# A change to a kernel

A Trainium2 kernel in raw Bass. Each change is traced through the code before it is run; then its result is given, and at the end why.

## The kernel

This version passes the check below. Parts that the changes do not touch are left out, as marked.

~~~python
from contextlib import ExitStack
import numpy as np
import concourse.bass as bass
from concourse import mybir
F32 = mybir.dt.float32
I32 = mybir.dt.int32
U32 = mybir.dt.uint32
BF16 = mybir.dt.bfloat16
F32R = mybir.dt.float32r
ALU = mybir.AluOpType
ACT = mybir.ActivationFunctionType
AX = mybir.AxisListType.X
P = 128
# ... lines 14 to 41 left out
        self.sem, self.n = sem, 0
    def then(self, inst):
        inst.then_inc(self.sem, 1)
        self.n += 1
        return self.n
    def hold(self, e):
        if self.n:
            e.wait_ge(self.sem, self.n)
class Sig:
    def __init__(self, sem, base):
        self.sem, self.base = sem, base
    def __call__(self, v):
        return self.sem, self.base + v
def past(e, sig, v):
    if v > 0:
        e.wait_ge(sig.sem, sig.base + v)
def done(inst, sig, when=True):
    if when:
        inst.then_inc(sig.sem, 1)
class Region:
    def __init__(self, ap, width_):
        self.ap, self.w, self.at = ap, width_, 0
# ... lines 64 to 70 left out
def views(tile, spec, at=0):
# ... lines 72 to 78 left out
def sems(k, kind, **totals):
    out = {}
    for n, total in totals.items():
        key = f"{kind}_{n}"
        if key not in k.counted:
            k.counted[key] = [k.ctx.enter_context(k.nc.semaphore(key)), 0]
        sem, base = k.counted[key]
        out[n] = Sig(sem, base)
        k.counted[key][1] = base + total
    return out
def setup(nc, ctx, dram, out):
# ... lines 90 to 92 left out
    sem = lambda n: ctx.enter_context(nc.semaphore(n))
    one = lambda n: Sig(sem(n), 0)
    k.cd, k.cp, k.ca, k.cq = (Chain(sem(f"s_{n}")) for n in ("dve", "pe", "act", "pool"))
# ... lines 96 to 106 left out
    k.C_tile = sb("C", width(CONST))
    k.C = views(k.C_tile, CONST)
    k.modT = sb("modT", 4 * 96)
    k.gbbc = sb("gbbc", 2048)
# ... lines 111 to 120 left out
    k.bank = [ctx.enter_context(nc.psum_tensor(f"ps{i}", [P, 512], F32)) for i in range(8)]
# ... lines 122 to 125 left out
def transpose(k, e, out, in_):
    return e.transpose(out, in_, k.C["ident"])
# ... lines 128 to 139 left out
    r.at = width(MODS)
# ... lines 141 to 154 left out
def modulation_dve(k, m, e):
# ... lines 156 to 165 left out
    for l in range(4):
        e.wait_ge(*k.s_mmm(l + 1))
        c.then(e.tensor_copy(k.modT[:, 96 * l:96 * l + 96], k.bank[l][:, 0:96]))
    v = k.modT[:, :].rearrange("p (l h j b) -> p (l h) j b", h=2, j=3, l=4)
# ... lines 170 to 176 left out
    c.then(e.scalar_tensor_tensor(out=b, in0=g, scalar=-1.0, in1=g, op0=ALU.mult, op1=ALU.max))
# ... lines 178 to 181 left out
def gate_rows_plan(k, l, no):
    g = K()
    g.l, g.no = l, no
    g.col = k.modT[:, 96 * l + 80:96 * l + 96]
    return g
def gate_rows_pe(k, g, e):
    for h in range(4):
        past(e, k.s_rows, 4 * g.no + h - 1)
        for j in range(4):
            b = 4 * h + j
            done(e.matmul(k.bank[7 - h % 2][:, 128 * j:128 * j + 128], g.col[:, b:b + 1].broadcast_to([P, 128]),
                          k.C["ident"], start=True, stop=True), k.s_row, j == 3)
def gate_rows_act(k, g, e):
    for h in range(4):
        e.wait_ge(*k.s_row(4 * g.no + h + 1))
        e.activation(k.gbbc[:, 512 * h:512 * h + 512], k.bank[7 - h % 2][:, :], ACT.Copy).then_inc(k.s_rows.sem, 1)
# ... lines 198 to 205 left out
    region.at = n0
# ... lines 207 to 231 left out
def layernorm_act(k, n, e):
    e.wait_ge(*k.s_var(n.th + 1))
    e.activation(n.v1, n.v1, ACT.Sqrt, bias=0.0, scale=1.0).then_inc(k.s_std.sem, 1)
    for b in range(NB):
        c = b // 2
        e.wait_ge(*k.s_turned(32 * n.no + 4 * c + 4))
        e.activation(k.HT[:, b * 256:(b + 1) * 256], k.bank[c % 4][:, (b % 2) * 256:(b % 2) * 256 + 256], ACT.Identity,
                     scale=k.modT[:, n.s_c + 16 + b:n.s_c + 17 + b],
                     bias=k.modT[:, n.s_c + b:n.s_c + b + 1]).then_inc(k.s_h.sem, 1)
ROOTS = 3
def group_root_dve(k, n, e, B, part):
    c, at = k.cd, slice(4 * B, 4 * B + 4)
# ... lines 244 to 268 left out
def group_out_act(k, n, e, B, bank):
    e.wait_ge(*k.s_turned(32 * n.no + 4 * B + 4))
    for b in (2 * B, 2 * B + 1):
        e.activation(k.HT[:, b * 256:(b + 1) * 256], bank[:, (b % 2) * 256:(b % 2) * 256 + 256], ACT.Identity,
                     scale=k.modT[:, n.s_c + 16 + b:n.s_c + 17 + b],
                     bias=k.modT[:, n.s_c + b:n.s_c + b + 1]).then_inc(k.s_h.sem, 1)
def attention_plan(k, l, no, w, t_w):
# ... lines 276 to 278 left out
    a.scale = a.d ** -0.5
    a.groups, a.units = NB * a.nG, 2 * NB * a.nG
    R, G, W = Region(k.T, TW), Region(k.gbbc, 2048), Region(k.W3, width(SM))
# ... lines 282 to 301 left out
    a.s = sems(k, "a", zero=2, part=4, keys=a.groups // 2, early=u, half=3 * u, merged=2 * u, masked=3 * u, shift=u, sshift=u, exps=u, sexp=u, inv=u, norm=2 * u, turn=2 * u,
# ... lines 303 to 308 left out
        at = lambda lag: i - lag if 0 <= i - lag < a.units else None
# ... lines 310 to 387 left out
    for i, at, odd, ahead, n in attention_rounds(a):
# ... lines 389 to 411 left out
def attention_dve(k, a, e):
    s, w, c_ = a.s, a.w, k.cd
# ... lines 414 to 416 left out
    e.scalar_tensor_tensor(out=a.isold, in0=k.C["ident"], scalar=-NEG, in1=k.C["mwin"][:, 0:128], op0=ALU.mult,
                           op1=ALU.add).then_inc(s["part"].sem, 1)
    e.tensor_tensor(a.isnew, k.C["ident"], k.C["tri"], ALU.add).then_inc(s["part"].sem, 1)
# ... lines 420 to 425 left out
    def project(step, n):
# ... lines 427 to 433 left out
        else:
# ... lines 435 to 438 left out
            bv = w["bv"][:, 64 * g:64 * g + 128].unsqueeze(1).broadcast_to([P, 2, 128])
# ... lines 440 to 444 left out
    old = k.C["mwin"][:, 0:128].unsqueeze(1).broadcast_to([P, 2, 128])
    def merge(i, bank):
        tiles = a.Sb[bank].rearrange("p (h t w) -> p t h w", h=2, t=2)
        e.wait_ge(*s["half"](3 * i + (1 if bank == 1 else 3)))
        e.copy_predicated(tiles[:, 0], old.bitcast(I32), tiles[:, 1]).then_inc(s["merged"].sem, 1)
    def mask(i, bank):
        sm, mx = a.Sm[i % 2], a.mxs[i % 4]
        e.wait_ge(*(s["half"](3 * i + 3) if bank == 2 else s["merged"](2 * i + 2 - bank)))
        for x in range(4 if bank == 2 else 2):
            if bank == 2:
                at, src, m, col = 512 + 128 * x, a.Sb[2][:, 128 * x:128 * x + 128], k.C["mwin"][:, 128:256], x
            else:
                h = 2 * bank + x
                at, src, m, col = 128 * h, a.Sb[bank][:, 256 * x:256 * x + 128], k.C["mcaus"][:, 0:128], 4 + h
            done(e.tensor_tensor_reduce(sm[:, at:at + 128], src, m, 1.0, -3.0e38, ALU.add, ALU.max, mx[:, col:col + 1]),
                 s["masked"], x == (3 if bank == 2 else 1))
    both = lambda ap: ap.rearrange("p (t h) -> p t h", t=2)
    def parted(t):
# ... lines 463 to 466 left out
        for j, is_ in enumerate((a.isold, a.isnew)):
            e.copy_predicated(a.PT[t % 2][:, 512 * j:512 * j + 512].rearrange("p (h w) -> p h w", h=4),
                              is_.unsqueeze(1).broadcast_to([P, 4, 128]).bitcast(I32),
                              a.Tb[0].rearrange("p (h w) -> p h w", h=4)).then_inc(s["odd"].sem, 1)
    def shift(i):
        ng, tk = a.ngs[i % 4], a.tks[i % 4]
        q0 = 8 * (i // 2 % a.nG) + 4 * (i % 2)
        over = lambda ap: ap[:, q0:q0 + 4].unsqueeze(1).broadcast_to([P, 2, 4])
# ... lines 475 to 493 left out
    for i, at, odd, ahead, n in attention_rounds(a):
        here = at(0) is not None
        last = n is not None and n % a.nG == a.nG - 1
        if here:
            past(e, s["exps"], i - 1)
            past(e, s["shift"], i - 3)
            merge(i, 1)
            merge(i, 0)
# ... lines 502 to 519 left out
        else:
            if last:
                b = n // a.nG
                ga = k.modT[:, 96 * a.l + 32 + b:96 * a.l + 33 + b]
# ... lines 524 to 528 left out
def attention_act(k, a, e):
# ... lines 530 to 546 left out
    def turned(i):
# ... lines 548 to 551 left out
        e.activation(a.PT[i % 2][:, 1024:1536], a.Tb[1][:, :], ACT.Copy, bias=0.0, scale=1.0).then_inc(s["even"].sem, 1)
    def outputs(v):
# ... lines 554 to 558 left out
        e.activation(a.oT[m % 2].rearrange("p (s a t q) -> p s t a q", s=2, a=2, t=2)[:, s4],
                     a.Ob[:, :].rearrange("p (t a q) -> p t a q", t=2, a=2), ACT.Copy, bias=0.0,
                     scale=1.0).then_inc(s["o"].sem, 1)
    project(0)
    for i, at, odd, ahead, n in attention_rounds(a):
# ... lines 564 to 570 left out
        if not odd:
            if ahead is not None:
                project(ahead)
            turned(t)
# ... lines 575 to 579 left out
        if odd:
            turned(t)
def attention_pool(k, a, e):
# ... lines 583 to 587 left out
    for i in range(a.units):
        e.wait_ge(*s["inv"](i + 1))
        for at, c in ((0, 4), (512, 0)):
            pr = a.Pr[i % 4][:, at:at + 512].rearrange("p (h t) -> p h t", h=4)
            e.tensor_tensor(pr, pr, a.rins[i % 4][:, c:c + 4].unsqueeze(2).broadcast_to([P, 4, 128]),
# ... lines 593 to 595 left out
def heads_plan(k, l, no, causal, w, t_w, norm):
    a = K()
    a.l, a.no, a.causal, a.w, a.t_w, a.norm = l, no, causal, w, t_w, norm
    a.scale = 8 ** -0.5
# ... lines 600 to 602 left out
    R, G = Region(k.T, TW), Region(k.gbbc, 2048)
# ... lines 604 to 620 left out
    a.s = sems(k, "h", side=n, free0=(n + 1) // 2, free1=n // 2, far=4 * a.slots, near=4 * a.slots, max=4 * a.slots,
# ... lines 622 to 782 left out
def heads_enter_dve(k, a, e):
    s, w, c_ = a.s, a.w, k.cd
    e.wait_ge(*a.t_w)
    c_.then(e.tensor_reduce(a.msel, k.C["ident"].rearrange("p (g x t) -> p x g t", g=4, t=2)[:, 0:4, :, :],
# ... lines 787 to 790 left out
    turned = k.C["ident"].rearrange("p (g c d) -> p c g d", g=2, c=2)
    for c in range(2):
        for i in range(2):
            c_.then(e.tensor_copy(a.rows[c][i][:, 16 * i:16 * i + 16].rearrange("p (g d) -> p g d", g=2),
                                  turned[:, c, :, 0:8]))
    c_.then(e.tensor_scalar(a.bga, k.modT[:, 96 * a.l + 32:96 * a.l + 48], w["bo"], None, ALU.mult))
    c_.hold(e)
    for c in range(4):
        done(e.tensor_scalar(a.pick[:, 128 * c:128 * c + 128], k.C["ones"], a.msel[:, c:c + 1], -1.0, ALU.mult, ALU.mult),
             s["ready"], c == 3)
def heads_dve(k, a, e, steps):
    s, w, c_ = a.s, a.w, k.cd
    filled = lambda step, n: s["side"](a.uses[step, n] + 1)
    e.wait_ge(*s["ready"](5))
    for step, n in steps:
# ... lines 806 to 814 left out
        elif step in ("near0", "near1"):
            b, c = divmod(n, 4)
            mx = a.mx[b % 2].rearrange("p (q g c) -> p q g c", q=2, g=4)
            for p in range(2):
                g = 2 * int(step[4]) + p
                e.wait_ge(*s["near"](4 * n + g + 1))
                if a.causal:
                    past(e, s["max"], 4 * n + g - 1)
                    e.tensor_tensor_reduce(a.junk[p][:, 0:128], a.near[p][:, 0:128], k.C["mcaus"][:, 128:256], 1.0,
                                           -3.0e38, ALU.add, ALU.max, mx[:, 0, g, c:c + 1])
                    e.tensor_tensor_reduce(a.junk[p][:, 128:384], a.near[p][:, 128:384], k.C["mcaus"], 1.0, -3.0e38, ALU.add,
# ... lines 826 to 829 left out
        elif step in PARTS and not a.causal:
# ... lines 831 to 833 left out
            bias = w[f"b{step[0]}3"][:, 2 * j:2 * j + 2].unsqueeze(2).broadcast_to([P, 2, 256])
# ... lines 835 to 865 left out
        elif step in ("nat0", "nat1"):
            qt = int(step[3])
            o3 = a.oN[n % 2][:, 128 * qt:128 * qt + 128].rearrange("p (h w) -> p h w", w=8)
# ... lines 869 to 874 left out
            e.tensor_tensor(o3, n3[:, :, 0:8], a.rin[qt].unsqueeze(2).broadcast_to([P, 16, 8]),
# ... lines 876 to 887 left out
def heads_act(k, a, e, steps):
# ... lines 889 to 891 left out
    for step, n in steps:
# ... lines 893 to 904 left out
        elif step == "lat":
# ... lines 906 to 908 left out
            e.activation(a.lats[n % 2][0:96, :], o[0:96, 0:256], ACT.Copy, bias=0.0, scale=1.0).then_inc(free.sem, 1)
        elif step in PARTS:
# ... lines 911 to 913 left out
            sign, mask = k.C["split"][:, at:at + 1], k.C["split"][:, at + 1:at + 2]
            past(e, s["far"], 8 * (2 * n + j - 4))
            if a.causal:
                past(e, s["low"], m - 1)
                o, free = heads_filled(a, e, step, n)
                e.activation(a.whole[m % 2], o[:, :], ACT.Copy, bias=0.0, scale=mask)
                e.activation(dst, o[:, :], ACT.Copy, bias=0.0, scale=sign).then_inc(free.sem, 1)
            else:
                e.wait_ge(*heads_taken(a, step, n))
                e.activation(dst, a.whole[m % 2], ACT.Copy, bias=0.0, scale=sign)
                e.activation(a.whole[m % 2], a.whole[m % 2], ACT.Copy, bias=0.0, scale=mask).then_inc(s["high"].sem, 1)
        elif step == "mt":
            past(e, s["far"], 16 * (n - 1))
            o, free = heads_filled(a, e, step, n)
            e.activation(a.mT[n % 2], o[:, 0:256], ACT.Copy, bias=0.0, scale=1.0).then_inc(free.sem, 1)
        elif step == "out":
# ... lines 930 to 934 left out
            e.activation(a.yT[n % 2], o[:, 0:256], ACT.Identity, bias=a.bga[:, n:n + 1],
                         scale=k.modT[:, 96 * a.l + 32 + n:96 * a.l + 33 + n]).then_inc(free.sem, 1)
        elif step == "back":
# ... lines 938 to 940 left out
            e.activation(a.oc[n % 2], o[:, 0:256], ACT.Copy, bias=0.0, scale=1.0).then_inc(free.sem, 1)
# ... lines 942 to 967 left out
def bc(ap, n):
    return ap.unsqueeze(len(ap.shape)).broadcast_to(list(ap.shape) + [n])
def rank(c, q, vals, n, C, out):
    C4 = C.rearrange("p (t e j) -> p t e j", e=n, j=n)
    for e in range(n):
        if e:
            c.then(q.tensor_tensor(C4[:, :, e, 0:e], vals[:, :, 0:e], vals[:, :, e:e + 1].broadcast_to([P, NT, e]),
                                   ALU.is_ge))
        c.then(q.tensor_tensor(C4[:, :, e, e:n], vals[:, :, e:n], vals[:, :, e:e + 1].broadcast_to([P, NT, n - e]),
# ... lines 977 to 990 left out
def gate_groups_plan(k, f, r, big):
# ... lines 992 to 994 left out
    f.C = big.get(4096).bitcast(BF16)
    f.one, f.row, f.later = [r.get(64).bitcast(BF16) for _ in range(2)], r.get(64).bitcast(BF16), r.get(256).bitcast(BF16)
    r.at = n0
    f.ranks = k.bank[4]
def gate_groups_pool(k, f, e):
    e.wait_ge(*k.s_aggr(32 * f.no + 32))
    for one, by in zip(f.one, (1.0, -1.0)):
        e.tensor_scalar(one, k.C["ident"], by, None, ALU.mult).then_inc(f.s["ready"].sem, 1)
# ... lines 1003 to 1008 left out
def gate_ranks_pe(k, f, e, js):
    o = f.ranks
    for j in js:
# ... lines 1012 to 1016 left out
        e.matmul(o[:, 32 * j + 32:512], f.one[0], f.C[:, 512 * j + 32 * j + 32:512 * j + 512], start=False, stop=False)
        x = j + 1
        done(e.matmul(o[:, 0:32 * x].rearrange("p (e t) -> p e t", t=32), f.one[1],
                      f.C[:, 0:512 * x].rearrange("p (e c t) -> p e c t", c=16, t=32)[:, :, x], start=False,
                      stop=(x == 15)), f.s["ranked"], x == 15)
def gate_groups_dve(k, f, q, between):
    c, l, w = k.cd, f.l, f.w
    s, m, g, gr, x_, wt, den, C = f.g
# ... lines 1025 to 1032 left out
    if l == 0:
        gb = w["gb"].unsqueeze(1).broadcast_to([P, NT, 16])
# ... lines 1035 to 1048 left out
    rank(c, q, g3, 4, C, gr3)
# ... lines 1050 to 1061 left out
    for j in range(15):
        x = 32 * j + 32
        q.tensor_tensor(f.C[:, 512 * j + x:512 * j + 512].rearrange("p (e t) -> p e t", t=NT),
                        m[:, x - 32:x].unsqueeze(1).broadcast_to([P, 15 - j, NT]),
# ... lines 1066 to 1068 left out
    c.then(q.scalar_tensor_tensor(out=wt, in0=f.ranks[:, :], scalar=4.0, in1=m, op0=ALU.is_lt, op1=ALU.mult))
# ... lines 1070 to 1080 left out
def fold_plan(k, l, no, gate, t_w, r):
# ... lines 1082 to 1086 left out
    r.at = 1024
# ... lines 1088 to 1091 left out
    f.acc, f.turn, f.turned = (k.bank[4], k.bank[5]), k.bank[6], k.bank[7]
    f.w2 = f.w["w2"].rearrange("p (x r d) -> p x r d", x=8, r=2)
    f.crow = k.crow
    f.s = sems(k, "f", logits=1, gexp=1, comb=1, ready=19, beats=15, ranked=1, gated=72, lifted=72, silu=72, hidden=72,
# ... lines 1096 to 1100 left out
def fold_rows(k, f, e):
# ... lines 1102 to 1105 left out
    for B in range(8):
        e.wait_ge(*f.d_co[B % 2](16 * (B // 2 + 1)))
        for x in range(8):
            u = 8 * B + x
            past(e, f.s["scaled"], u - 2)
            for r in range(2):
                e.dma_start(f.cB[u % 3][64 * r:64 * r + 64, :],
                            f.crow[2 * x + r:2 * x + r + 1, 512 * B:512 * B + 512].broadcast_to([64, 512])).then_inc(
# ... lines 1114 to 1119 left out
    B, x = divmod(u - FOLD_LAG, 9)
    return (B + 1,) if x == 2 and 1 <= B < 7 else ()
def fold_pe(k, f, e):
# ... lines 1123 to 1125 left out
    for u in range(72 + FOLD_LAG):
# ... lines 1127 to 1129 left out
        if u < 72:
# ... lines 1131 to 1135 left out
            e.matmul(k.bank[2 * (u % 2)][:, :], w1, x, start=True, stop=True).then_inc(s["gated"].sem, 1)
# ... lines 1137 to 1146 left out
        if d >= 0:
            B, x_e = divmod(d, 9)
            hh = f.h[d % len(f.h)]
            if x_e == 7 and B:
                past(e, k.s_h, (16 * f.norm.no + 2 * B - 2) if B > 1 else 0)
                group_turn_pe(k, f.norm, e, B - 1, f.turned)
# ... lines 1153 to 1166 left out
def fold_act(k, f, e):
# ... lines 1168 to 1170 left out
    for u in range(72 + FOLD_LAG):
        if u < 72:
            e.wait_ge(*s["gated"](u + 1))
            past(e, s["hidden"], u - 1)
            e.activation(f.sg[u % 2], k.bank[2 * (u % 2)][:, :], ACT.Silu, bias=0.0, scale=1.0).then_inc(s["silu"].sem, 1)
        for g in fold_turns(u):
# ... lines 1177 to 1179 left out
            e.activation(f.cT[g % 2][0:16, :], f.turn[0:16, :], ACT.Copy, bias=0.0,
                         scale=1.0).then_inc(s["ct"].sem, 1)
        B, x_e = divmod(u - FOLD_LAG, 9)
        if x_e == 8 and B >= 1:
            group_out_act(k, f.norm, e, B - 1, f.turned)
# ... lines 1185 to 1187 left out
def fold_dve(k, f, e):
    s, c_ = f.s, k.cd
# ... lines 1190 to 1195 left out
        B, x_e = divmod(u, 9)
# ... lines 1197 to 1203 left out
    def end(B):
        rows = lambda ap: ap.rearrange("p (b t d) -> p b t d", b=2, t=2)
        g = k.gbbc[:, 256 * B:256 * B + 256].rearrange("p (b d) -> p b d", b=2).unsqueeze(2).broadcast_to([P, 2, 2, 128])
# ... lines 1207 to 1227 left out
        B, x_e = divmod(u - FOLD_LAG, 9)
        if B and x_e == 0:
            end(B - 1)
        elif B and x_e in (2, 3, 4):
            group_root_dve(k, f.norm, e, B - 1, x_e - 2)
        elif B and x_e in (5, 6):
# ... lines 1234 to 1242 left out
def moe_plan(k, l, no, gate, t_w, r):
# ... lines 1244 to 1254 left out
    f.s = sems(k, "f", logits=1, gexp=1, comb=1, ready=19, beats=15, ranked=1, gated=u, lifted=u, silu=u, hidden=u, half=8,
# ... lines 1256 to 1261 left out
    B, x = divmod(u - MOE_LAG, 16)
    return (B + 1,) if x == 4 and 0 <= B < 7 else ()
def moe_pe(k, f, e):
    s, w, l, E = f.s, f.w, f.l, f.E
    for sem, v in f.ends:
        e.wait_ge(sem, v)
    for u in range(8 * E + MOE_LAG):
# ... lines 1269 to 1271 left out
        if u < 8 * E:
# ... lines 1273 to 1276 left out
            e.matmul(k.bank[2 * (u % 2)][:, :], w1, x, start=True, stop=True).then_inc(s["gated"].sem, 1)
# ... lines 1278 to 1313 left out
def moe_act(k, f, e):
# ... lines 1315 to 1317 left out
    for sem, v in f.ends:
        e.wait_ge(sem, v)
    for u in range(8 * E + MOE_LAG):
        x_e = u % E
        if u < 8 * E:
            e.wait_ge(*s["gated"](u + 1))
# ... lines 1324 to 1326 left out
        for g in moe_turns(u):
            e.wait_ge(*s["ctp"](g + 1))
            e.activation(f.cT[0:16, 512 * g:512 * g + 512], f.turn[0:16, :], ACT.Copy, bias=0.0,
                         scale=1.0).then_inc(s["ct"].sem, 1)
        B, x_e = divmod(u - MOE_LAG, E)
# ... lines 1332 to 1336 left out
def moe_dve(k, f, e):
    s, w, l, E, c_ = f.s, f.w, f.l, f.E, k.cd
    for sem, v in f.ends:
        e.wait_ge(sem, v)
    def hidden(u):
# ... lines 1342 to 1345 left out
        e.scalar_tensor_tensor(out=f.h[u % len(f.h)], in0=k.bank[2 * (u % 2) + 1][:, :], scalar=w["b3"][:, x_e:x_e + 1],
# ... lines 1347 to 1351 left out
    at = [None] * 4
# ... lines 1353 to 1358 left out
        B, x_e = divmod(d, E)
# ... lines 1360 to 1387 left out
def moe_pool(k, f, e):
# ... lines 1389 to 1391 left out
    for B in range(8):
# ... lines 1393 to 1397 left out
        for hb in range(2):
            b = 2 * B + hb
            g = k.gbbc[:, 128 * b:128 * b + 128].unsqueeze(1).broadcast_to([P, 2, 128])
# ... lines 1401 to 1409 left out
def pick_plan(k, l, no, gate, t_w, r):
# ... lines 1411 to 1414 left out
    f.S, f.Y, f.A, f.E0 = r.many(4, 256)
# ... lines 1416 to 1434 left out
    f.s = sems(k, "f", logits=1, gexp=1, gated=16, lifted=16, silu=16, hidden=16, down=8)
    f.s |= sems(k, "p", asked=COUNTS + 4, answered=COUNTS + 4, shifted=1, numbers=1, numbered=1, turned=16, taken=16, split=1,
# ... lines 1437 to 1442 left out
def pick_rows(k, f, e):
    e.wait_ge(*k.s_rows(4 * f.gate.no + 4))
    for j in range(2):
        e.dma_start(f.hrow.rearrange("(b t p) d -> p b t d", t=2, p=128)[:, :, j, 128:256],
                    k.gbbc[:, :].rearrange("p (b d) -> p b d", d=128)).then_inc(f.d_row, 16)
# ... lines 1448 to 1450 left out
def pick_back(k, f, e, g):
    past(e, f.s["taken"], g - 3)
    for j in range(4):
        i = 4 * g + j
        done(transpose(k, e, k.bank[g % 4][:, 128 * j:128 * j + 128], k.HT[:, 128 * i:128 * i + 128]), f.s["turned"], j == 3)
def pick_pe(k, f, e):
    s, w, banks = f.s, f.w, (k.bank[5], k.bank[6])
    for sem, v in f.ends:
        e.wait_ge(sem, v)
    e.wait_ge(*k.s_rows(4 * f.gate.no + 4))
    e.matmul(k.bank[7][:, 0:128], k.C["ones"], k.C["tri"], start=True, stop=True)
    e.matmul(k.bank[7][:, 128:256], k.C["tri"], k.C["ones"], start=True, stop=True).then_inc(s["numbers"].sem, 1)
# ... lines 1463 to 1467 left out
    e.matmul(banks[1][:, 0:8], k.C["ones"][0:8, :], f.top[0:8, :], start=True, stop=True).then_inc(s["answered"].sem, 1)
    pick_back(k, f, e, 2)
    pick_back(k, f, e, 3)
    for n in range(COUNTS):
        e.wait_ge(*s["asked"](n + 3))
        e.matmul(banks[n % 2][:, 0:8], k.C["ones"], f.c8, start=True, stop=True).then_inc(s["answered"].sem, 1)
# ... lines 1474 to 1476 left out
    e.matmul(banks[0][:, :], k.C["tri"], f.two, start=True, stop=True)
    e.matmul(banks[1][:, :], k.C["ones"], f.two, start=True, stop=True).then_inc(s["answered"].sem, 1)
# ... lines 1479 to 1481 left out
    for i in range(NT):
# ... lines 1483 to 1487 left out
        if i == 8:
            e.wait_ge(*s["asked"](COUNTS + 4))
            e.matmul(k.bank[6][:, 0:8], k.C["ones"], f.c8, start=True, stop=True).then_inc(s["answered"].sem, 1)
    e.wait_ge(*s["place"](1))
    for x in range(8):
        e.wait_ge(f.d_in[x % 3], 64 * (x // 3 + 1))
        past(e, s["taken"], x + 7)
        for j in range(4):
            done(transpose(k, e, k.bank[6 + x % 2][:, 128 * j:128 * j + 128], f.xg[x % 3][:, 256 * j:256 * j + 128]),
                 s["turned"], j == 3)
        e.wait_ge(*s["taken"](x + 9))
        for u in (2 * x, 2 * x + 1):
            past(e, s["silu"], u - 1)
            e.matmul(k.bank[2 * (u % 2)][:, :], w["w1"][:, 128 * u:128 * u + 128], f.xT[x % 2], start=True,
                     stop=True).then_inc(s["gated"].sem, 1)
# ... lines 1503 to 1513 left out
def pick_act(k, f, e):
    s = f.s
    gate_rows_act(k, f.gate, e)
    for sem, v in f.ends:
        e.wait_ge(sem, v)
    def back(g):
        e.wait_ge(*s["turned"](g + 1))
        e.activation(f.hx[:, 512 * g:512 * g + 512], k.bank[g % 4][:, :], ACT.Copy, bias=0.0,
# ... lines 1522 to 1524 left out
    e.activation(f.nlo.rearrange("p (n e) -> p n e", e=8), bc(number, 8), ACT.Copy, bias=0.0, scale=1.0)
    e.activation(f.nhi.rearrange("p (n e) -> p n e", e=8), bc(number[:, 0:4], 8), ACT.Copy, bias=0.0, scale=1.0)
    e.activation(f.ntile.rearrange("p (n e) -> p n e", e=32), bc(number[:, 0:32], 32), ACT.Copy, bias=0.0, scale=128.0)
    e.activation(f.own, k.bank[7][:, 128:129], ACT.Copy, bias=0.0, scale=1.0).then_inc(s["numbered"].sem, 1)
# ... lines 1529 to 1534 left out
    for x in range(8):
        e.wait_ge(*s["turned"](x + 9))
        past(e, s["lifted"], 2 * x - 2)
        e.activation(f.xT[x % 2], k.bank[6 + x % 2][:, :], ACT.Copy, bias=0.0, scale=1.0).then_inc(s["taken"].sem, 1)
        for u in (2 * x, 2 * x + 1):
            e.wait_ge(*s["gated"](u + 1))
# ... lines 1541 to 1543 left out
def pick_dve(k, f, q):
    c_, s, banks = k.cd, f.s, (k.bank[5], k.bank[6])
    S, Y, A, E0 = f.S, f.Y, f.A, f.E0
    sg, kk, t, cd, pr, thr, mx, need, c8 = f.sg, f.kk, f.t, f.cd, f.pr, f.thr, f.mx, f.need, f.c8
    e_t = lambda ap: ap.rearrange("p (t e) -> p e t", e=8)
    over = lambda ap: ap.unsqueeze(1).broadcast_to([P, NT, 8])
    for sem, v in f.ends:
# ... lines 1551 to 1558 left out
    q.tensor_scalar(f.top[0:8, 0:8], k.C["ident"][0:8, 0:8], thr[0:8, 0:1], None, ALU.mult).then_inc(s["asked"].sem, 1)
# ... lines 1560 to 1611 left out
    B = f.slot
# ... lines 1613 to 1621 left out
    c_.then(q.scalar_tensor_tensor(out=Y, in0=Y, scalar=1.0, in1=B, op0=ALU.add, op1=ALU.mult))
# ... lines 1623 to 1633 left out
    at = lambda ap: ap.rearrange("p (t h e) -> p t h e", h=4, e=8)
    each = lambda ap: v3(ap, 8).unsqueeze(2).broadcast_to([P, NT, 4, 8])
    c_.then(q.tensor_tensor(at(f.is_hi), v3(f.nhi, 8).unsqueeze(1).broadcast_to([P, NT, 4, 8]), each(f.hi), ALU.is_equal))
# ... lines 1637 to 1646 left out
    for i in range(NT):
        past(q, s["found"], i - 7)
        q.tensor_tensor(v3(f.is_lo[i % 8], 8), v3(f.nlo, 8),
                        f.lo[:, 8 * i:8 * i + 8].unsqueeze(1).broadcast_to([P, 128, 8]),
# ... lines 1651 to 1685 left out
def pick_pool(k, f, e):
    s, cp = f.s, k.cq
# ... lines 1688 to 1690 left out
    for v in range(3):
        cp.then(e.tensor_copy(f.parts[v], src))
        cp.hold(e)
        if v < 2:
            cp.then(e.tensor_copy(back, f.parts[v]))
            cp.hold(e)
            cp.then(e.tensor_tensor(r, src, back, ALU.subtract))
            cp.hold(e)
# ... lines 1699 to 1722 left out
def soft_plan(k, no, *t_w):
    f = K()
    f.no, f.w, f.t_w = no, views(k.W1, L1F), t_w
    r, rg = Region(k.T, TW), Region(k.gbbc, 2048)
    f.mxn = rg.get(1024)
    f.yt = r.get(2048)
# ... lines 1729 to 1732 left out
    f.E = r.many(2, 2048) + [f.yt, k.W2[:, 4096:6144]]
    f.bias, f.eighths = k.QK[0:16, 0:2048], k.QK[0:16, 2048:2176]
    r.at = n1
# ... lines 1736 to 1739 left out
    r.at = n1
    f.ET = [r.get(8192), f.w["ew"]]
    rw.at = 0
    f.dl, f.mT = rw.many(2, 512), rw.get(512)
    f.mb, f.yo, f.all = rw.many(2, 512), rw.many(2, 512), rw.many(2, 512)
    f.s1 = sems(k, "soft", turned=8, htok_a=4, htok_d=4, bias_a=1, bias_d=1, logits=4 * NT, taken=4 * NT, max=NT, slot=NT,
                shift=NT, exps=NT, inv=NT, soft=NT, gather=NT)
    f.s2 = sems(k, "soft", xt=1, turned=4, stats=1, std=1, norm=1, tanh=1, back=4, copied=4, y=4, yt=4)
    f.s3 = sems(k, "soft", turned=8, mT=8, sel=8, mb=8, logits=128, shift=128, exps=128, added=8, total=8, inv=16, soft=128,
                comb=128, gate=8, x=8)
    f.s3["yt"] = sems(k, "s3", yt=8)["yt"]
# ... lines 1751 to 1753 left out
    for sem, v in f.t_w:
        e.wait_ge(sem, v)
def soft_pe(k, f, e):
    s, w, bank = f.s1, f.w, k.bank
    soft_enter(k, f, e)
    for g in range(8):
        past(e, s["htok_a"] if g % 2 else s["htok_d"], g // 2 - 1)
        for j in range(4):
            i = 4 * g + j
            done(transpose(k, e, bank[g % 4][:, 128 * j:128 * j + 128], k.HT[:, 128 * i:128 * i + 128]), s["turned"],
# ... lines 1764 to 1782 left out
    s = f.s2
    e.wait_ge(*s["xt"](1))
    for t in range(16):
        done(transpose(k, e, bank[t // 4][:, 128 * (t % 4):128 * (t % 4) + 128], f.xt[:, 128 * t:128 * t + 128]),
             s["turned"], t % 4 == 3)
# ... lines 1788 to 1800 left out
    e.wait_ge(*f.s2["yt"](4))
    def most(B):
        past(e, s["mb"], B)
        past(e, s["x"], B - 2)
        for j in range(4):
            i = 4 * B + j
            done(transpose(k, e, turn[0:32, 128 * j:128 * j + 128], f.mxn[:, 32 * i:32 * i + 32]), s["turned"], j == 3)
    def spread(B):
        e.wait_ge(*s["mT"](B + 1))
        e.matmul(turn[:, :], k.C["sel32"][0:32, :], f.mT[0:32, :], start=True, stop=True).then_inc(s["sel"].sem, 1)
    most(0)
    spread(0)
    for n in range(SOFT_STEPS):
        B, t = divmod(n, 16)
# ... lines 1815 to 1818 left out
        if t == 1 and 1 <= B <= 8:
# ... lines 1820 to 1822 left out
            e.matmul(bank[3 + b % 2][:, :], k.C["same32"], f.all[b % 2], start=True, stop=True).then_inc(s["total"].sem, 1)
        m = n - 16 - SOFT_LAG
        if 0 <= m < 128:
# ... lines 1826 to 1829 left out
            e.matmul(bank[5 + b % 2][:, :], f.yt[:, 128 * c:128 * c + 128], f.ET[b % 2][:, 512 * c:512 * c + 512],
                     start=(c == 0), stop=(c == 15)).then_inc(s["comb"].sem, 1)
        b = B - 2
        if t == SOFT_LAG + 1 and 0 <= b < 8:
            e.wait_ge(*s["gate"](b + 1))
            e.wait_ge(*s["mb"](min(b + 3, 8)))
            for j in range(4):
                done(transpose(k, e, turn[:, 128 * j:128 * j + 128], f.yo[b % 2][:, 128 * j:128 * j + 128]), s["yt"], j == 3)
# ... lines 1838 to 1841 left out
def soft_dve(k, f, e):
    s, w, bank, c_ = f.s1, f.w, k.bank, k.cd
    turn = bank[7]
    soft_enter(k, f, e)
    for g in range(0, 8, 2):
        e.wait_ge(*s["turned"](g + 1))
        e.tensor_copy(f.htok[:, 512 * g:512 * g + 512], bank[g % 4][:, :]).then_inc(s["htok_d"].sem, 1)
    e.wait_ge(*s["bias_a"](1))
    e.scalar_tensor_tensor(out=f.bias, in0=w["phib"][0:16, :], scalar=k.C["split"][0:16, 1:2], in1=f.bias.bitcast(F32),
# ... lines 1851 to 1868 left out
    s = f.s2
# ... lines 1870 to 1873 left out
    for j in range(4):
        e.wait_ge(*s["turned"](j + 1))
# ... lines 1876 to 1895 left out
    for q in range(4):
        e.wait_ge(*s["y"](q + 1))
        e.tensor_tensor(f.yt[:, 512 * q:512 * q + 512], bank[4 + q][:, :], f.eb[:, 512 * q:512 * q + 512],
                        ALU.add).then_inc(s["yt"].sem, 1)
    s = f.s3
    e.wait_ge(*f.s2["yt"](4))
    for n in range(SOFT_STEPS):
        B, t = divmod(n, 16)
# ... lines 1904 to 1919 left out
        if t == SOFT_LAG + 2 and 0 <= b < 8:
            x = k.X[:, 512 * b:512 * b + 512]
            e.wait_ge(*s["yt"](b + 1))
# ... lines 1923 to 1926 left out
def soft_act(k, f, e):
    s, w, bank = f.s1, f.w, k.bank
    soft_enter(k, f, e)
    for g in range(1, 8, 2):
        e.wait_ge(*s["turned"](g + 1))
        e.activation(f.htok[:, 512 * g:512 * g + 512], bank[g % 4][:, :], ACT.Copy).then_inc(s["htok_a"].sem, 1)
    e.activation(f.bias, w["phib"][0:16, :], ACT.Copy, scale=k.C["split"][0:16, 0:1])
    e.activation(f.eighths, k.C["ones"][0:16, :], ACT.Copy, scale=0.125).then_inc(s["bias_a"].sem, 1)
    for i in range(NT + 1):
        if i < NT:
            past(e, s["slot"], i - 1)
            past(e, s["shift"], i - 1)
            for j in range(4):
                e.wait_ge(*s["logits"](4 * i + j + 1))
                e.activation(f.L[i % 2][:, 512 * j:512 * j + 512], bank[j][:, :], ACT.Copy).then_inc(s["taken"].sem, 1)
# ... lines 1942 to 1944 left out
    s = f.s2
# ... lines 1946 to 1950 left out
    e.wait_ge(*f.s2["yt"](4))
    def most(B):
        e.wait_ge(*s["turned"](B + 1))
        past(e, s["sel"], B)
        e.activation(f.mT[0:32, :], bank[7][0:32, :], ACT.Copy).then_inc(s["mT"].sem, 1)
    def spread(B):
        e.wait_ge(*s["sel"](B + 1))
        past(e, s["shift"], 16 * (B - 1))
        e.activation(f.mb[B % 2], bank[7][:, :], ACT.Copy).then_inc(s["mb"].sem, 1)
    most(0)
    spread(0)
    for n in range(SOFT_STEPS):
        B, t = divmod(n, 16)
# ... lines 1964 to 1969 left out
        if t == SOFT_LAG and 0 <= b < 8:
            e.wait_ge(*s["comb"](16 * b + 16))
            past(e, s["yt"], b - 1)
            for h in range(2):
                g = 96 + 80 + 2 * b + h
                done(e.activation(f.yo[b % 2][:, 256 * h:256 * h + 256], bank[5 + b % 2][:, 256 * h:256 * h + 256],
                                  ACT.Copy, scale=k.modT[:, g:g + 1]), s["gate"], h == 1)
# ... lines 1977 to 1980 left out
def soft_pool(k, f, e):
# ... lines 1982 to 1994 left out
    s, cp = f.s3, k.cq
    e.wait_ge(*f.s2["yt"](4))
    for n in range(128):
        B, t = divmod(n, 16)
# ... lines 1999 to 2004 left out
        else:
            cp.hold(e)
# ... lines 2007 to 2009 left out
        else:
            cp.then(m)
LORA, LORA4, MIX, TDA, TDB, KP, RP, VP, GP = 0, 1, 2, 7, 8, 9, 10, 11, 12
def rwkv_plan(k, no, w, *t_w):
    f = K()
    f.no, f.w, f.t_w = no, w, t_w
# ... lines 2016 to 2022 stand in the diff
    f.dxa, f.xm, f.lor, f.lor4 = r.many(2, 512), r.get(512), r.get(512), r.get(512)
    f.xin = rw.many(5, 512)
    f.wA, f.dd, f.kk, f.rr, f.vv = r1.get(512), r.many(2, 512), r.many(2, 512), r.many(2, 512), rw.many(2, 512)
    f.Pq, f.Qq, f.Rr, f.Kr, f.TT = rw.get(512), rw.get(512), r.many(2, 512), r.many(2, 512), r.many(2, 512)
    f.AT = [r1.many(2, 512) for _ in range(2)]
    f.off = [r1.many(2, 256) for _ in range(2)]
    f.lev = [k.C["lev"][:, 128 * i:128 * i + 128] for i in range(8)]
# ... lines 2030 to 2033 left out
    for sem, v in f.t_w:
# ... lines 2035 to 2043 left out
def prod(f, B, i, hd):
    return f.s["prod"], 18 * B + 2 * i + hd + 1
def merged(f, B, i, hd):
    return f.s["merge"], 16 * B + 2 * i + hd + 1
SLOTS, LEAD = 14, 3
def rwkv_rounds(front, pairs, back):
# ... lines 2050 to 2052 left out
    for B in range(9):
# ... lines 2054 to 2065 left out
            pass
        for _ in p:
            pass
    t, u = back(6), back(7)
    for _ in range(LEAD):
        next(t)
# ... lines 2072 to 2078 stand in the diff
    w, s = f.w, f.s
    x = k.HT[:, 512 * B:512 * B + 512]
    def proj(i, *parts):
        u = 13 * B + i
        bk = k.bank[4 + u % 3]
        past(e, *taken(f, *divmod(u - 3, 13)))
# ... lines 2085 to 2093 left out
    def proj_t(i, wt, q):
        u = 13 * B + i
        bk = k.bank[4 + u % 3]
        past(e, *taken(f, *divmod(u - 3, 13)))
        past(e, *taken(f, B, MIX + q))
        for j in range(4):
# ... lines 2100 to 2111 stand in the diff
            proj(MIX + q, (128, 0, 512, w["B"][:, 128 * q:128 * q + 128], f.lor))
        else:
            proj(MIX + q, (128, 0, 512, w["B"][0:32, 512:640], f.lor4[0:32, :]))
    yield
    proj_x(TDA, 64, w["tdA"], 0)
    past(e, *taken(f, B, TDA))
# ... lines 2118 to 2127 left out
def rwkv_pairs_pe(k, f, e, B):
    s = f.s
    for i in range(9):
# ... lines 2131 to 2141 left out
        elif i == 0:
            past(e, *merged(f, B - 1, 7, 1))
        else:
            past(e, *merged(f, B, i - 2, 1))
        for j, (o, a, b) in enumerate(cols):
            for hd in range(2):
                q = slice(64 * hd, 64 * hd + 64)
                done(e.matmul(k.bank[hd + 2 * (n % 2)][:, o:o + 128], Kx[q, a:a + 128], ra[q, b:b + 128], start=True,
                              stop=True), s["prod"], j == len(cols) - 1)
# ... lines 2151 to 2155 left out
def rwkv_y_pe(k, f, e, B):
# ... lines 2157 to 2159 left out
    past(e, f.s2["x"], B - 1)
    past(e, *merged(f, B, 7, 1))
    past(e, *taken(f, B, VP))
    e.wait_ge(*s["off"](B + 1))
    for hd in range(2):
        for j in range(4):
            o = y[:, 128 * j + 64 * hd:128 * j + 64 * hd + 64]
            vs = lambda q: v[:, 128 * q + 64 * hd:128 * q + 64 * hd + 64]
            e.matmul(o, f.AT[B % 2][hd][:, 128 * j:128 * j + 128], vs(j), start=True, stop=(j % 2 == 0))
            if j % 2:
                b = j // 2
# ... lines 2171 to 2177 stand in the diff
        past(e, *taken(f, 7, GP))
    elif B == 7:
        e.wait_ge(*f.s["off"](8))
    else:
        e.wait_ge(*f.s["yo"](B + 2))
    e.wait_ge(*s["normed"](B + 1))
    o = rwkv_bank(k, B, 0)
    for j in range(4):
        done(transpose(k, e, o[:, 128 * j:128 * j + 128], y[:, 128 * j:128 * j + 128]), s["turned"], j == 3)
# ... lines 2187 to 2199 stand in the diff
        k.cp.then(transpose(k, e, k.bank[7][:, 128 * i:128 * i + 128], f.w[n]))
    rwkv_rounds(lambda B: rwkv_front_pe(k, f, e, B), lambda B: rwkv_pairs_pe(k, f, e, B),
                lambda B: rwkv_back_pe(k, f, e, B))
def rwkv_front_act(k, f, e, B):
    w, s = f.w, f.s
    bank = lambda i: k.bank[4 + (13 * B + i) % 3]
# ... lines 2206 to 2224 left out
    e.activation(d, d, ACT.Exp, scale=-1.0).then_inc(s["decay"].sem, 1)
# ... lines 2226 to 2228 left out
    e.activation(f.kk[B % 2], bank(KP)[:, :], ACT.Copy).then_inc(s["ra"].sem, 1)
# ... lines 2230 to 2232 left out
    past(e, s["prod"], 18 * (B - 2) + 2)
    e.activation(f.rr[B % 2], bank(RP)[:, :], ACT.Copy).then_inc(s["ra"].sem, 1)
    yield
    past(e, *filled(f, B, VP))
    past(e, s["ym"], B - 1)
    e.activation(f.vv[B % 2], bank(VP)[:, :], ACT.Copy).then_inc(s["ra"].sem, 1)
    yield
    past(e, *filled(f, B, GP))
# ... lines 2241 to 2253 stand in the diff
        past(e, s["ym"], B - 1)
        done(e.activation(f.off[hd][B % 2], k.bank[hd + 2 * (n % 2)][:, 0:256], ACT.Copy), s["off"], hd == 1)
# ... lines 2256 to 2262 stand in the diff
    for q in range(8):
        n, c = 8 * B + q, y[:, 64 * q:64 * q + 64]
        done(e.activation(c, c, ACT.Identity, scale=f.sd[:, n:n + 1], bias=f.nm[:, n:n + 1]), s["normed"], q == 7)
        if q % 2:
            yield
    for q in range(2):
# ... lines 2269 to 2282 stand in the diff
    k.ca.then(e.activation(f.gb, k.bank[7][:, 0:256:128], ACT.Copy))
    rwkv_rounds(lambda B: rwkv_front_act(k, f, e, B), lambda B: rwkv_pairs_act(k, f, e, B),
                lambda B: rwkv_back_act(k, f, e, B))
def rwkv_front_dve(k, f, e, B):
    w, s, c_ = f.w, f.s, k.cd
    x, dx = k.HT[:, 512 * B:512 * B + 512], f.dxa[B % 2]
    bank = lambda i: k.bank[4 + (13 * B + i) % 3]
# ... lines 2290 to 2294 left out
    yield
    for q in range(5):
        yield
        past(e, *filled(f, B, MIX + q))
        past(e, *filled(f, B - 1, (TDA, KP, VP, RP, GP)[q]))
# ... lines 2300 to 2306 stand in the diff
    k.cd.then(e.bn_stats(f.st[q], f.yall[:, 512 * B + 64 * q:512 * B + 64 * q + 64]))
def rwkv_spread(k, f, e, B, q):
    n = 8 * B + q
    e.bn_aggr(f.mvy[:, 2 * n:2 * n + 2], f.st[q]).then_inc(f.s["st"].sem, 1)
def rwkv_pairs_dve(k, f, e, B):
    s, c_ = f.s, k.cd
    d, kq, rq = f.dd[B % 2], f.kk[B % 2], f.rr[B % 2]
    T_, at_T = d, s["decay"](B + 1)
    def merge(i):
        for hd in range(2):
            o3 = f.AT[B % 2][hd].rearrange("p (t s) -> p t s", t=4)
            b3 = k.bank[hd + 2 * ((9 * B + i) % 2)].rearrange("p (t s) -> p t s", t=4)
            mk = f.lev[i].unsqueeze(1).broadcast_to([P, 4, 128])
            past(e, *prod(f, B, i, 1))
            if i == 0:
                past(e, s["ym"], B - 1)
                e.tensor_tensor(o3, b3, mk, ALU.mult).then_inc(s["merge"].sem, 1)
            else:
                past(e, *merged(f, B, i - 1, hd))
                e.copy_predicated(o3, mk.bitcast(I32), b3).then_inc(s["merge"].sem, 1)
    e.wait_ge(*s["zero"](4))
    for i in range(9):
# ... lines 2329 to 2333 left out
        if i > 1:
            past(e, *prod(f, B, i - 2, 1))
        else:
            past(e, s["prod"], 18 * B)
# ... lines 2338 to 2340 left out
        else:
# ... lines 2342 to 2354 left out
            if i < 8:
                T3 = T_[:, 0:512 // h].rearrange("p (n two) -> p n two", two=2)
                nb = 256 // h
                e.wait_ge(*at_T)
                c_.hold(e)
                c_.then(e.tensor_tensor(Ph[:, :, 1, :], Ph[:, :, 1, :], T3[:, :, 0:1].broadcast_to([P, nb, h]), ALU.mult))
                e.wait_ge(*s["rk"](8 * B + i + 1))
# ... lines 2362 to 2368 stand in the diff
    c, at = k.cd, slice(8 * B, 8 * B + 8)
    v, t, y, m = f.sv, f.sy, f.sd[:, at], f.nm[:, at]
    mv = f.mvy.rearrange("p (t c) -> p t c", c=2)
    if B == 7:
        for q in range(8):
            rwkv_stats(k, f, e, 7, q)
# ... lines 2375 to 2382 left out
    for i in range(3):
        c.then(e.tensor_tensor(t, y, y, ALU.mult))
        c.hold(e)
        c.then(e.tensor_tensor(t, t, v, ALU.mult))
        c.hold(e)
        c.then(e.tensor_scalar(t, t, -0.5, 1.5, ALU.mult, ALU.add))
        c.hold(e)
        c.then(e.tensor_tensor(y, y, t, ALU.mult))
# ... lines 2391 to 2401 stand in the diff
def rwkv_dve(k, f, e):
    rwkv_enter(k, f, e)
    rwkv_rounds(lambda B: rwkv_front_dve(k, f, e, B), lambda B: rwkv_pairs_dve(k, f, e, B),
                lambda B: rwkv_back_dve(k, f, e, B))
def rwkv_front_pool(k, f, e, B):
    s = f.s
# ... lines 2408 to 2420 left out
def rwkv_back_pool(k, f, e, B):
    y = f.yall[:, 512 * B:512 * B + 512]
    for q in range(8):
        yield
    e.wait_ge(*f.s2["yn"](B + 1))
    e.tensor_tensor(y, y, f.gall[:, 512 * B:512 * B + 512], ALU.mult).then_inc(f.s2["yg"].sem, 1)
# ... lines 2427 to 2432 left out
def program(nc, dram, out, phases):
    ctx = ExitStack()
    with ctx:
# ... lines 2436 to 2448 left out
        a1 = f0.after = heads_plan(k, 1, 2, True, dict(sm, wo=sm["wproj"], bo=sm["bproj"]), d["sm"], ln[2])
# ... lines 2450 to 2459 left out
        a3 = f3.after = heads_plan(k, 3, 6, False, dict(sm, wo=sm["o3"], bo=sm["bo3"]), d["sm"], ln[6])
# ... lines 2461 to 2566 left out
def _constants():
# ... lines 2568 to 2582 left out
    return {
        "ident": np.eye(128), "mwin": np.concatenate([old, caus], 1),
# ... lines 2585 to 2590 left out
    at = 0
# ... lines 2592 to 2599 left out
def _rows(a):
    return np.broadcast_to(np.asarray(a).reshape(1, -1), (128, np.asarray(a).size))
# ... lines 2602 to 2605 left out
def _spread(a):
    x = a.reshape(-1, 2, 2, 2, 2, 1, 8).transpose(0, 1, 4, 2, 3, 5, 6)
    return np.broadcast_to(x, x.shape[:5] + (4, 8)).reshape(a.shape[0], 512)
# ... lines 2609 to 2612 left out
def _layouts(i):
# ... lines 2614 to 2645 left out
    g["eb"] = {"eb": np.broadcast_to(eb, (16, 4, 32, 128)).reshape(16, 128, 128).transpose(1, 0, 2).reshape(128, 2048)}
    Bl = A["L2_attn_B_lora"]
    col = lambda n: A[n].reshape(-1)
    g["sm"] = {
# ... lines 2650 to 2656 left out
        "WoT": A["L2_attn_Wo"].T, "gam": _rows(A["L2_attn_gn_gamma"]), "bet": _rows(A["L2_attn_gn_beta"]),
        "q3": _spread(A["L3_attn_Wq"].T), "k3": _spread(A["L3_attn_Wk"].T), "v3": A["L3_attn_Wv"].T, "o3": _spread_rows(A["L3_attn_Wo"].T),
# ... lines 2659 to 2661 left out
    g["l2f"] = {
        "wg": A["L2_ffn_Wg"].T, "w1": tw(A["L2_ffn_W1"]), "b1": A["L2_ffn_b1"].T, "w3": tw(A["L2_ffn_W3"]),
        "b3": A["L2_ffn_b3"].T, "w2": tw(A["L2_ffn_W2"]), "b2": A["L2_ffn_b2"],
# ... lines 2665 to 2686 left out
~~~

## The check

Each version is built for the chip and then run in the instruction-level simulator with its race detector on. The run must end, and the outputs must be finite and agree with the reference within bounds. A version can fail by a data race, a semaphore race, a deadlock, NaN or inf, wrong values, a read of memory that it has not written, or a refusal by the build. The simulator fills memory that was never written with NaN and refuses most reads of bytes that still belong to an earlier tile.

## Change 1, to the kernel above

~~~diff
--- before.py
+++ after.py
@@ -2016,7 +2016,7 @@
     r, r1, rw = Region(k.T, TW), Region(k.W1, width(L1F)), Region(k.W2, width(L2F))
     f.s = sems(k, "r1", **dict.fromkeys(("zero", "proj", "ra", "rd", "decay", "lev", "prod", "merge", "off",
         "ym", "yo", "st", "dx", "xm", "one", "rk", "root"), 0))
-    f.s2 = sems(k, "r2", **dict.fromkeys(("normed", "turned", "yn", "out", "gated", "yt", "x", "yg"), 0))
+    f.s2 = sems(k, "r2", **dict.fromkeys(("normed", "turned", "yn", "yt", "x", "yg"), 0))
     f.st = r.many(8, 6)
     f.yall, f.gall = r1.many(2, 4096)
     f.mvy, f.sd, f.nm, f.sv, f.sy, f.gb = r.get(128), r.get(64), r.get(64), r.get(8), r.get(8), r.get(2)
@@ -2072,7 +2072,7 @@
     for _ in range(SLOTS):
         next(t, None)
         next(u, None)
-BACKS = {6: (4, 5, 6), 7: (0, 1, 2)}
+BACKS = {6: (4, 5), 7: (0, 1)}
 def rwkv_bank(k, B, i):
     return k.bank[BACKS[B][i] if B in BACKS else 7]
 def rwkv_front_pe(k, f, e, B):
@@ -2100,12 +2100,21 @@
             c = slice(128 * j, 128 * j + 128)
             e.matmul(bk[:, c], x[:, c], wt, start=True, stop=False)
             done(e.matmul(bk[:, c], f.xin[q][:, c], wt, start=False, stop=True), s["proj"], j == 3)
+    def gates(*hs):
+        for h in hs if B == 0 else ():
+            for j in range(4):
+                m = e.matmul(k.bank[h][:, 128 * j:128 * j + 128],
+                             k.modT[:, 224 + 4 * h + j:225 + 4 * h + j].broadcast_to([P, 128]), k.C["ident"],
+                             start=True, stop=True)
+                if j == 3:
+                    k.cp.then(m)
     e.wait_ge(*s["xm"](B + 1))
     yield
     proj(LORA, (128, 0, 512, w["A"][:, 0:128], f.xm))
     yield
     proj(LORA4, (32, 0, 512, w["A"][:, 128:160], f.xm))
     for q in range(5):
+        gates(*((q - 1,) if q else ()))
         past(e, *taken(f, B, LORA if q < 4 else LORA4))
         yield
         if q < 4:
@@ -2171,7 +2180,7 @@
                 done(e.matmul(o, f.off[hd][B % 2][:, 128 * b:128 * b + 128], vs(j - 1), start=False, stop=True),
                      s["ym"], j == 3 and hd == 1)
 def rwkv_back_pe(k, f, e, B):
-    s, y, z = f.s2, f.yall[:, 512 * B:512 * B + 512], f.gall[:, 512 * B:512 * B + 512]
+    s, y = f.s2, f.yall[:, 512 * B:512 * B + 512]
     for q in range(6):
         yield
     if B == 6:
@@ -2187,13 +2196,11 @@
     for q in range(3):
         yield
     e.wait_ge(*s["yg"](B + 1))
-    e.matmul(rwkv_bank(k, B, 1)[:, :], f.w["WoT"], y, start=True, stop=True).then_inc(s["out"].sem, 1)
-    for q in range(3):
-        yield
-    e.wait_ge(*s["gated"](B + 1))
-    o = rwkv_bank(k, B, 2)
+    o = rwkv_bank(k, B, 1)
     for j in range(4):
-        done(transpose(k, e, o[:, 128 * j:128 * j + 128], z[:, 128 * j:128 * j + 128]), s["yt"], j == 3)
+        b = 2 * B + j // 2
+        done(e.matmul(o[:, 128 * j:128 * j + 128], y[:, 128 * j:128 * j + 128], k.gbbc[:, 128 * b:128 * b + 128],
+                      start=True, stop=True), s["yt"], j == 3)
 def rwkv_pe(k, f, e):
     rwkv_enter(k, f, e)
     for i, n in enumerate(("gam", "bet")):
@@ -2241,13 +2248,26 @@
     e.activation(f.gall[:, 512 * B:512 * B + 512], bank(GP)[:, :], ACT.Silu, bias=0.0, scale=1.0).then_inc(s["ra"].sem, 1)
 def rwkv_pairs_act(k, f, e, B):
     s = f.s
+    def merge(i):
+        h = 1 << (i - 1)
+        for hd in range(2):
+            o3 = f.AT[B % 2][hd].rearrange("p (t s) -> p t s", t=4)
+            b3 = k.bank[hd + 2 * ((9 * B + i) % 2)].rearrange("p (t s) -> p t s", t=4)
+            past(e, *prod(f, B, i, 1))
+            past(e, *merged(f, B, i - 1, 1))
+            for at in range(0, 128, 2 * h):
+                done(e.activation(o3[at:at + h, :, at + h:at + 2 * h], b3[at:at + h, :, at + h:at + 2 * h], ACT.Copy),
+                     s["merge"], at + 2 * h == 128)
     def y(b):
         e.wait_ge(*s["ym"](b + 1))
         e.activation(f.yall[:, 512 * b:512 * b + 512], k.bank[7][:, :], ACT.Copy).then_inc(s["yo"].sem, 1)
     for i in range(9):
         if i == 3 and B:
             y(B - 1)
+        if i >= 7:
+            merge(i - 1)
         yield
+    merge(7)
     n = 9 * B + 8
     past(e, *prod(f, B, 8, 1))
     for hd in range(2):
@@ -2256,7 +2276,7 @@
     if B == 7:
         y(B)
 def rwkv_back_act(k, f, e, B):
-    s, w, y, z = f.s2, f.w, f.yall[:, 512 * B:512 * B + 512], f.gall[:, 512 * B:512 * B + 512]
+    s, y = f.s2, f.yall[:, 512 * B:512 * B + 512]
     yield
     k.ca.hold(e)
     e.wait_ge(*f.s["root"](B + 1))
@@ -2269,14 +2289,6 @@
         yield
     e.wait_ge(*s["turned"](B + 1))
     e.activation(y, rwkv_bank(k, B, 0)[:, :], ACT.Identity, scale=f.gb[:, 0:1], bias=f.gb[:, 1:2]).then_inc(s["yn"].sem, 1)
-    for q in range(3):
-        yield
-    e.wait_ge(*s["out"](B + 1))
-    o = rwkv_bank(k, B, 1)
-    for h in range(2):
-        g = 192 + 32 + 2 * B + h
-        done(e.activation(z[:, 256 * h:256 * h + 256], o[:, 256 * h:256 * h + 256], ACT.Copy,
-                          scale=k.modT[:, g:g + 1]), s["gated"], h == 1)
 def rwkv_act(k, f, e):
     rwkv_enter(k, f, e)
     e.wait_ge(k.cp.sem, 2)
@@ -2300,7 +2312,13 @@
         e.scalar_tensor_tensor(out=f.xin[q], in0=bank(MIX + q)[:, :], scalar=w["lam"][:, q:q + 1], in1=dx,
                                op0=ALU.add, op1=ALU.mult).then_inc(s["rd"].sem, 1)
     for q in range(5):
+        if B == 0 and q:
+            e.wait_ge(k.cp.sem, 2 + q)
+            c_.then(e.tensor_tensor(k.gbbc[:, 512 * q - 512:512 * q].rearrange("p (b d) -> p b d", b=4),
+                                    k.bank[q - 1].rearrange("p (b d) -> p b d", b=4),
+                                    w["WoT"].unsqueeze(1).broadcast_to([P, 4, 128]), ALU.mult))
         yield
+    c_.hold(e)
 def rwkv_stats(k, f, e, B, q):
     e.wait_ge(*f.s["yo"](B + 1))
     past(e, f.s["st"], 8 * B + q - 7)
@@ -2362,7 +2380,7 @@
                 c_.then(e.tensor_tensor(Qh[:, :, 0, :], Qh[:, :, 0, :], T3[:, :, 1:2].broadcast_to([P, nb, h]), ALU.mult))
                 T_ = f.TT[i % 2]
                 at_T = (c_.sem, c_.then(e.tensor_tensor(T_[:, 0:nb], T3[:, :, 0], T3[:, :, 1], ALU.mult)))
-        if i >= 1:
+        if 1 <= i < 7:
             merge(i - 1)
         yield
 def rwkv_back_dve(k, f, e, B):
@@ -2391,11 +2409,11 @@
         c.hold(e)
     e.scalar_tensor_tensor(out=m, in0=mv[:, at, 0], scalar=-1.0, in1=y, op0=ALU.mult,
                            op1=ALU.mult).then_inc(f.s["root"].sem, 1)
-    for q in range(13):
+    for q in range(12):
         yield
     x = k.X[:, 512 * B:512 * B + 512]
     e.wait_ge(*f.s2["yt"](B + 1))
-    e.tensor_tensor(x, x, rwkv_bank(k, B, 2)[:, :], ALU.add).then_inc(f.s2["x"].sem, 1)
+    e.tensor_tensor(x, x, rwkv_bank(k, B, 1)[:, :], ALU.add).then_inc(f.s2["x"].sem, 1)
     e.wait_ge(*f.s2["x"](B + 1))
     for j in range(4):
         stats(k, e, 4 * B + j)
~~~

### Trace

1. The diff in order.
 - `f.s2` loses `out` and `gated`.
 - `BACKS` becomes two banks per block: (4, 5) for B=6, (0, 1) for B=7.
 - `rwkv_front_pe` gains `gates`, which writes banks 0..3 at B=0 and increments `k.cp`.
 - `rwkv_back_pe` replaces the WoT matmul and the transposes by four matmuls `y` x `k.gbbc`, signalling `yt`.
 - `rwkv_pairs_act` gains `merge`: ACT writes `f.AT` from banks 0..3 and increments `merge`.
 - `rwkv_back_act` loses the `out` wait and the `gated` scaling.
 - `rwkv_front_dve` fills `k.gbbc` at B=0, and a `c_.hold` follows.
 - `rwkv_pairs_dve` limits its merges to `1 <= i < 7`.
 - `rwkv_back_dve` has 12 yields and reads bank slot 1.

2. Names. `out` and `gated` in `f.s2` have no printed use left in the RWKV code. The back uses slots 0 and 1 only, and both entries of `BACKS` have them. Closed as far as the printed lines go.

3. Gate rows. At B=0, `gates(q-1)` for q=1..4 writes bank h=0..3 with columns `224+4h+j`. That is 192+32+b with b=4h+j running 0..15, the same columns the removed code used (`192 + 32 + 2 * B + h`). Each group increments `k.cp` once. Two earlier transposes (`gam`, `bet`) left it at 2, so the values are 3, 4, 5, 6. DVE waits `2 + q` = 3..6 before reading bank q-1. The counts agree. DVE reads one PSUM input and one SBUF input (`WoT` broadcast to [P,4,128]), which is legal. It writes gbbc columns 512(q-1)..512q, filling all 2048.

4. Is the new output the right quantity? For chunk j, `y[:, 128j:]` is the stationary [d, tokens] and `gbbc[:, 128b:]` = WoT times the gate along the output column. The product is [tokens, d_out], which is what the removed transpose gave. b = 2B + j//2 goes with 256 columns per batch. At B=7, j=3, b=15 and the columns end at 2048. Right.

5. Waits in the back. PE waits `yg(B+1)`, which Pool raises after `yn(B+1)`, which ACT raises after reading bank slot 0. Bank 7 may therefore be rewritten by the new matmuls. DVE waits `yt(B+1)`, incremented once per block at j==3. Closed by `e.wait_ge(*s["yg"](B + 1))`.

6. Are ACT's merge operands legal? For i=6, h=32: partitions 0..31 and 64..95, columns 32..63 and 96..127. For i=7, h=64: partitions 0..63, columns 64..127. Reads are PSUM, writes SBUF, starts 0 and 64. Whether the mask `lev[i]` selects the same squares lies in omitted lines, but the shape fits a level hierarchy. Each hd increments once, at the last square (`at + 2 * h == 128`: 64+64 and 0+128). ScalarE is strict FIFO by the Trainium skill's PSUM page, and for i=7 the wait on `merged(f, B, 6, 1)` also covers ACT's own earlier writes.

7. The trip counts. The scheme is `merged(f, B, i, hd)` = 16B + 2i + hd + 1, so a block must add exactly 16: levels 0..7, two each. DVE with `1 <= i < 7` runs `merge(i - 1)` for i=1..6, levels 0..5: 12 increments. ACT needs levels 6 and 7: 4 increments.

8. ACT's loop by hand for B=0, `for i in range(9)`:
 - i=0..6: no merge.
 - i=7: `if i >= 7` gives `merge(6)`; `merge` goes 12 -> 14.
 - i=8: `merge(i - 1)` is `merge(7)`; it waits prod 16 and merged(0,6,1) = 14; `merge` goes 14 -> 16.
 - After the loop: `merge(7)` again. Its waits are already met; `merge` goes 16 -> 18.
Is anything guarding the second call? No condition stands on that line, and the definition of `merge` has no count. Level 7 is merged twice, and the block adds 18.

9. Does the repeat alone do harm? It reads banks 2 and 3 (n=7 is odd) and writes the same AT squares. `rwkv_y_pe` waits both merged(B,7,1) and `off(B+1)`, and ACT raises `off` after the repeat. The y matmuls are therefore ordered. Values written are the same if the banks are unchanged.

10. The banks: pairs of block 1, i=0 have n=9, again banks 2 and 3. The printed wait in that branch is `past(e, *merged(f, B - 1, 7, 1))` = 16, met by ACT's first `merge(7)`. ACT's second one still reads banks 2 and 3, so PE may write them beneath it. The Trainium skill's PSUM page says a TensorE write and a ScalarE read of one bank and quadrant at once are a collision. A front wait of PE on a later ACT `ra` increment might order this one; the interleave in `rwkv_rounds` is omitted.

11. Block 1 independent of that. `merge` stands at 18 before any of its levels, or is heading there.
 - DVE `merge(1)` waits merged(1,0,0) = 17 and merged(1,0,1) = 18, both coverable by the surplus, so these two waits no longer prove its own `merge(0)`.
 - PE i=2 (n=11, banks 2 and 3) waits merged(1,0,1) = 18, which the surplus can meet too. By this wait the level 0 release no longer protects them.
 - ACT in block 1: `merge(6)` waits merged(1,5,1) = 28, but the surplus lets 28 come after DVE's level 4.
The surplus grows by 2 per block: 4 before block 2, 14 before block 7.

12. Could this be a semaphore race first? ACT's surplus increments 17 and 18 and DVE's block 1 increments come from two engines and may be unordered, so a wait for 17 could be met by either. That is a real alternative. It shows only at block 1's waits, whereas the access of step 10 follows directly on value 16. Could it be a deadlock? Counts only run ahead, so no wait starves.

13. Weighing. The gate fold, the new output matmuls and the bank choice hold up. The double `merge(7)` is certain from the printed loop. It leaves PSUM banks 2 and 3 read by ACT and rewritten by PE without order, and in every later block the merge waits release early. The forecast is a data race on these banks or on `f.AT`, with a semaphore race as second choice.

Verdict before the run: it fails with a data race (chance of passing: 4 in 100).

### Result

The version failed with a data race.

~~~text
PsumBankConflict: PSUM bank conflict (core 0): Activation READ(ps2) and the earlier PE WRITE(ps2) both use PSUM bank 2, partitions 0-31, and nothing orders them: the earlier instruction is PE instruction #11071 and engine Activation is only synchronized with PE instructions through #11063.
Prior Instruction I-17494 :  PE Matmult out=[dt.float32@ps2_set+384:[[512, 128], [1, 128]]] in=[dt.float32@T_set+5826:[[11028, 64], [1, 128]], dt.float32@T_set+7362:[[11028, 64], [1, 128]]] start_tensor_calc=True stop_tensor_calc=True tile_size=(64, 128) tile_position=(0, 0)  update:S[r1_prod]++1
Current Instruction I-52770 : ACT Activation wait:S[r1_merge]>=14 out=[dt.float32@W1_set+8768:[[12304, 64], [128, 4], [1, 64]]] in=[dt.float32@ps2_set+64:[[512, 64], [128, 4], [1, 64]], 0, 1, 0] func=ActivationFunctionType.Copy  update:S[r1_merge]++1
~~~

## Trying a fix

Steps 8 and 10 found this fault. The ACT read of `ps2` waiting `r1_merge` >= 14 is block 0's repeated `merge(7)`, `hd` 0. PE #11071 wrote `ps2` for block 1, level 0; Activation is synchronized only through PE #11063. The level must be merged once.

~~~diff
--- before.py
+++ after.py
@@ -2268,5 +2268,4 @@
             merge(i - 1)
         yield
-    merge(7)
     n = 9 * B + 8
     past(e, *prod(f, B, 8, 1))
~~~

The call at `i == 8` remains, so ACT adds 4 and DVE 12, exactly the 16 per block that `merged` counts. PE then rewrites banks 2 and 3 only after level 7 has been read. The remaining call keeps its place in program order, so no new wait arises. The left-out interleave in `rwkv_rounds` could still hide a later deadlock, and the new gate fold could hold a second race; both look less likely than a pass. Chance of passing: 88 in 100.

The patched version passed the check.

The run confirms that the trailing call was the fault: with that line gone the simulated check passes, though the patched version was not run on a chip. The patch cures the race and gives up nothing of the change, since ACT still merges levels 6 and 7. The doubts about the left-out interleave in `rwkv_rounds` and about a second race in the gate fold did not show; both parts ran in the passing build. No other printed place repeats a level.

## Why change 1 failed

The rule comes from `merged`: a block adds exactly 16, and 16B + 16 says that level 7's banks have been read for the last time. Before the change DVE alone merged, under `if i >= 1`, each level once and with no call after the loop, so no merge read a bank after its release.

A chip could be harmed too, if the two accesses overlap: by the Trainium skill's PSUM page, a TensorE write against a ScalarE read on one bank and quadrant raises `PSUM_COLLISION`, and colliding reads return wrong data. Even without overlap, block 1 products could be copied into block 0's `AT`.

The trace in hindsight. Step 8 decided it by running `range(9)` and finding the second `merge(7)`; step 10 tied it to value 16 and banks 2 and 3. The recount agrees: 12 DVE plus 6 ACT increments make 18; merged(1,0,1) = 18; merged(1,5,1) = 28; the surplus is 14 before block 7. Step 10 left open whether an `ra` wait orders the pair, and the message settles that nothing does. Step 6 left the squares of `lev[i]` to omitted lines; the pass of the patched version supports its reading. The early releases of step 11 and the semaphore race of step 12 were not what the check reported; both grow from the surplus, which the patched version lacks.

To carry over. When part of a counted merge loop moves to another engine, list the level run on each trip and after the loop, and check that each level runs once and the block adds exactly what the wait formula assumes. Then check that every read of a bank comes before the increment that frees it, or is ordered before the next write of that bank in some other way.
